# A change to a kernel

A Trainium2 kernel in Tile for eight cores. Each change is traced through the code before it is run; then its result is given, and at the end why.

## The inputs

From the reference program:

~~~python
kernel_name = 'mk_seq_preln_d1_jaxref_r2_9c740d'
~~~

The reference program's inputs, by name, type and shape, before any split over the cores:

~~~text
L0_attn_x: bfloat16 [8, 1024, 512]
L0_attn_W_DQ: bfloat16 [512, 128]
L0_attn_W_UQ: bfloat16 [128, 512]
L0_attn_W_QR: bfloat16 [128, 256]
L0_attn_W_DKV: bfloat16 [512, 128]
L0_attn_W_UK: bfloat16 [128, 512]
L0_attn_W_UV: bfloat16 [128, 512]
L0_attn_W_KR: bfloat16 [512, 16]
L0_attn_W_O: bfloat16 [512, 512]
L0_ffn_w_gate: bfloat16 [1408, 512]
L0_ffn_w_up: bfloat16 [1408, 512]
L0_ffn_w_down: bfloat16 [512, 1408]
~~~

## The kernel

This version passes the check below. Parts that the changes do not touch are left out, as marked.

~~~python
import ml_dtypes
import numpy as np
from concourse import mybir
BF = mybir.dt.bfloat16
F32 = mybir.dt.float32
U16 = mybir.dt.uint16
U32 = mybir.dt.uint32
ALU = mybir.AluOpType
ACTF = mybir.ActivationFunctionType
AX = mybir.AxisListType
CORES = ("core_a", "core_b", "hbm")
S, D, H, DH, DR = 1024, 512, 16, 32, 16
SCALE = 1.0 / float(np.sqrt(np.float32(48.0)))
MAXSUM = 0.99 * float(np.exp(80.0 * SCALE))
MINSUM = 0.005
PR = dict(prep=12.0, proj=[15.0, 30.0, 60.0], att=[18.0, 22.0, 30.0, 40.0, 52.0, 66.0, 82.0, 100.0], dp=1.3,
          ffn=[14.0, 18.0, 30.0, 42.0, 56.0, 72.0, 90.0, 110.0], cc=1.5, xt=2.0, qk=3.0, win=0.03,
          vh=[-1.0] * 8, vx=[-1.0] * 8, qh=[1.0] * 6 + [-1.0] * 2, qx=[1.0] * 6 + [-1.0] * 2, hm=[1.0] * 6 + [-1.0] * 2,
          x2=[-1.0] * 8, xn=[-1.0] * 8, xm=[-1.0] * 8, rope=[-1.0, 1.0, 1.0, 1.0])
def input_shard_spec():
    return {
        "L0_attn_x": (CORES, None, None),
        "L0_ffn_w_gate": ("hbm", ("core_a", "core_b")),
        "L0_ffn_w_up": ("hbm", ("core_a", "core_b")),
        "L0_ffn_w_down": (CORES, None),
    }
def _tables():
# ... lines 28 to 32 left out
    tq = np.concatenate([np.ones((32, S), np.float32), cs] * 2, 0)
# ... lines 34 to 38 left out
    ident = np.eye(128, dtype=np.float32)
# ... lines 40 to 47 left out
    bfc = np.zeros((128, 128 + 128 + 128 + 512 + S), np.float32)
    bfc[:, 896:] = 1.0 / (MINSUM * np.arange(1, S + 1, dtype=np.float32))
    bfc[:, 0:128] = ident
    bfc[:, 128:256] = np.tile(selk, (4, 1))
    bfc[:, 256:384] = onehot.transpose(1, 0, 2).reshape(128, 128)
    bfc[:, 384:896] = sel.transpose(1, 0, 2).reshape(128, 512)
    return tq, np.tile(cs, (4, 1)), bfc.astype(ml_dtypes.bfloat16)
class Buf:
    def __init__(self, gr, tag):
        self.gr, self.tag, self.tile, self.ops, self.first = gr, tag, None, [], None
    def __call__(self, dtype=None):
        t = self.tile
        return t if dtype is None else t[:].bitcast(dtype)
class Op:
    __slots__ = ("eng", "dur", "fn", "deps", "p", "acq", "bufs", "end", "n", "start", "lab", "why")
class Graph:
    CROSS, SAME = 0.2, {"P": 0.0, "A": 0.12, "D": 0.13, "G": 0.1, "S": 0.0}
    def __init__(self):
        self.lab = ""
        self.ops, self.wr, self.rd, self.tags, self.late, self.marks = [], {}, {}, {}, {}, {}
    def buf(self, tag):
        return Buf(self, tag)
    def mark(self, name):
        return self.marks.setdefault(name, ("mark", name))
    def op(self, eng, dur, fn, r=(), w=(), p=0.0, acq=()):
        o = Op()
        o.eng, o.dur, o.fn, o.p, o.acq, o.bufs, o.end, o.n, o.lab = eng, dur, fn, p, [], set(), None, len(self.ops), self.lab
        deps = set()
        for k in r:
            deps.update(self.wr.get(k, ()))
        for k in w:
            deps.update(self.wr.get(k, ()))
            deps.update(self.rd.get(k, ()))
        for k in r:
            self.rd.setdefault(k, []).append(o)
        for k in w:
            self.wr[k] = [o]
            self.rd[k] = []
        for k in list(r) + list(w) + list(acq):
            b = k if isinstance(k, Buf) else k[0]
            if isinstance(b, Buf) and b not in o.bufs:
                o.bufs.add(b)
                b.ops.append(o)
                if b.first is None:
                    b.first = o
                    o.acq.append(b)
                else:
                    deps.add(b.first)
        o.deps = [d for d in deps if d is not o]
        self.ops.append(o)
        return o
    def schedule(self):
        engs = "PADGS"
        free = {e: 0.0 for e in engs}
# ... lines 102 to 106 left out
        for o in self.ops:
            o.end = None
            need[o] = len(o.deps)
            for d in o.deps:
                succ[d].append(o)
            if not o.deps:
                avail[o.eng].append((o, 0.0, None))
        def ring_time(o):
            t, who = 0.0, None
            cnt = {}
            for b in o.acq:
# ... lines 118 to 120 left out
                if k >= 0:
                    if k >= len(h):
                        return None
                    for d in h[k].ops:
                        if d.end is None:
                            return None
                        if d.end + self.CROSS > t:
                            t, who = d.end + self.CROSS, ("ring " + b.tag, d)
            return t, who
        for _ in range(len(self.ops)):
            best = None
            for e in engs:
                ready = []
                for x in avail[e]:
                    rt = ring_time(x[0]) if x[0].acq else (0.0, None)
                    if rt is not None:
                        ready.append((max(free[e], x[1], rt[0]), x, rt))
                if ready:
                    lim = min(x[0] for x in ready) + PR["win"]
                    eb = min((x for x in ready if x[0] <= lim), key=lambda x: (x[1][0].p, x[1][0].n))
                    if best is None or eb[0] < best[0]:
                        best = eb
            assert best is not None, "no op can run"
            t, x, rt = best
            o, td, who = x
            o.why = ("eng", self.prev.get(o.eng))
            if t > free[o.eng]:
                o.why = ("dep", who) if td >= rt[0] else rt[1]
            o.start, o.end = t, t + o.dur
            self.prev[o.eng] = o
            if o.eng != "S":
                free[o.eng] = o.end
            for b in o.acq:
                hist[b.tag].append(b)
            avail[o.eng].remove(x)
            out.append(o)
            for q in succ[o]:
                need[q] -= 1
                if need[q] == 0:
                    tq, w = 0.0, None
                    for d in q.deps:
                        y = d.end + (self.SAME[q.eng] if d.eng == q.eng else self.CROSS)
                        if y > tq:
                            tq, w = y, d
                    avail[q.eng].append((q, tq, w))
        self.span = max(o.end for o in out)
        return out
    def show(self):
        for e in "PADG":
            b = [0.0] * 40
            for o in self.ops:
                if o.eng == e:
                    x = o.start
                    while x < o.end:
                        k = int(x // 10)
                        y = min(o.end, 10 * k + 10)
                        b[k] += y - x
                        x = y + 1e-9
            print("PREDICTED", e, " ".join(f"{10 * v:3.0f}" for v in b[:int(self.span // 10) + 1]))
    def emit(self, o):
        for b in o.acq:
            pool, shape, dt, n = self.tags[b.tag]
            pool = pool or self.late[b.tag][0]
            b.tile = pool.tile(shape, dt, name=b.tag + str(o.n), tag=b.tag)
        o.fn()
def kernel(tc, ins, outs):
    nc = tc.nc
    out = outs[0]
    V, SC, G, PE = nc.vector, nc.scalar, nc.gpsimd, nc.tensor
    tq_np, cs_np, bfc_np = _tables()
    tq_d = nc.inline_tensor(tq_np)
    cs_d = nc.inline_tensor(cs_np)
    bfc_d = nc.inline_tensor(bfc_np)
    import contextlib
    with contextlib.ExitStack() as st:
# ... lines 196 to 205 left out
        xt = cst.tile([128, 8, 512], BF, name="xt")
        xv = ins["L0_attn_x"][:, :, :].rearrange("o (t p) d -> p (o t) d", p=128)
        nc.sync.dma_start(out=xt[:, 0:2, :], in_=xv[:, 0:2, :])
        wdq = cst.tile([128, 4, 128], BF, name="wdq")
        wdkv = cst.tile([128, 4, 128], BF, name="wdkv")
        wkr0 = cst.tile([128, 4, 16], BF, name="wkr0")
        wuq0 = cst.tile([128, 512], BF, name="wuq0")
        wqr0 = cst.tile([128, 256], BF, name="wqr0")
        wuk0 = cst.tile([128, 512], BF, name="wuk0")
        wuv = cst.tile([128, 512], BF, name="wuv")
        wo = cst.tile([128, 4, 512], BF, name="wo")
        tq = cst.tile([128, S], F32, name="tq")
        cst32 = cst.tile([128, S], F32, name="cst32")
        bfc = cst.tile([128, 896 + S], BF, name="bfc")
        kview = lambda n: ins[n][:, :].rearrange("(c p) m -> p c m", p=128)
        wn = wq1.tile([128, 2112], BF, name="wn")
        gv = lambda n: ins[n][:, :].rearrange("(i p) k -> p i k", p=64)
        wn_g = wn[:, 0:1408].rearrange("p (i k) -> p i k", k=128)
        half = lambda d, t, k: nc.sync.dma_start(out=t[:, 256 * k:256 * k + 256], in_=d[:, 256 * k:256 * k + 256])
        nc.scalar.dma_start(out=wn_g[0:64], in_=gv("L0_ffn_w_gate"))
        nc.sync.dma_start(out=wn_g[64:128], in_=gv("L0_ffn_w_up"))
        nc.scalar.dma_start(out=wn[0:64, 1408:2112], in_=ins["L0_ffn_w_down"][:, 0:704])
        nc.sync.dma_start(out=wn[64:128, 1408:2112], in_=ins["L0_ffn_w_down"][:, 704:1408])
        nc.scalar.dma_start(out=bfc[:, 0:896], in_=bfc_d[:, 0:896])
        nc.sync.dma_start(out=wdq[:], in_=kview("L0_attn_W_DQ"))
        nc.scalar.dma_start(out=wdkv[:], in_=kview("L0_attn_W_DKV"))
        nc.gpsimd.dma_start(out=wkr0[:], in_=kview("L0_attn_W_KR"))
        half(cs_d, cst32, 0)
        nc.sync.dma_start(out=wuq0[:], in_=ins["L0_attn_W_UQ"][:, :])
        nc.sync.dma_start(out=wqr0[:], in_=ins["L0_attn_W_QR"][:, :])
        nc.sync.dma_start(out=wuk0[:], in_=ins["L0_attn_W_UK"][:, :])
        half(tq_d, tq, 0)
        nc.sync.dma_start(out=wuv[:], in_=ins["L0_attn_W_UV"][:, :])
        for c in range(1, 4):
            nc.sync.dma_start(out=xt[:, 2 * c:2 * c + 2, :], in_=xv[:, 2 * c:2 * c + 2, :])
            half(cs_d, cst32, c)
            half(tq_d, tq, c)
            if c == 1:
                nc.sync.dma_start(out=wo[:], in_=kview("L0_attn_W_O"))
        nc.sync.dma_start(out=bfc[:, 896:], in_=bfc_d[:, 896:])
        ident = bfc[:, 0:128]
        selk = bfc[:, 128:256]
        onehot = lambda g: bfc[:, 256 + 32 * g:288 + 32 * g]
        sel = lambda g: bfc[:, 384 + 128 * g:512 + 128 * g]
        mhalf = cst.tile([128, 2], F32, name="mhalf")
        V.memset(mhalf[:], -0.5)
        okay = cst.tile([128, 128], BF, name="okay")
        oks = cst.tile([128, 1], BF, name="oks")
        okall = cst.tile([128, 8, 1], BF, name="okall")
        bad = cst.tile([1, 1], mybir.dt.int32, name="bad")
        okay1 = cst.tile([128, 1], BF, name="okay1")
        cnt = cst.tile([1, 1], F32, name="cnt")
        G.memset(okay[:], 1.0)
        G.memset(okay1[:], 1.0)
        wkr = cst.tile([128, 4, 32], BF, name="wkr")
        wqp = cst.tile([128, 16, 64], BF, name="wqp")
        wkp = cst.tile([128, 16, 64], BF, name="wkp")
        G.memset(wkp[:], 0.0)
        kT = cst.tile([128, 8, S], BF, name="kT")
        vS = cst.tile([128, 8, 512], BF, name="vS")
        mine = wq1.tile([128, 2112], BF, name="mine")
        wq = wn
        allw = cst.tile([128, 8, 2112], BF, name="allw")
        opened = []
        class Cur:
            g = None
            def __getattr__(self, k):
                return getattr(Cur.g, k)
            def __setattr__(self, k, v):
                setattr(Cur.g, k, v)
        gr = Cur()
        op = lambda *a, **k: Cur.g.op(*a, **k)
        B = lambda tag: Cur.g.buf(tag)
        TAGS = {
# ... lines 280 to 282 left out
        }
        for n, shape, dt, k in (
                ("xn", [128, 512], BF, 2), ("xnT", [128, 4, 256], BF, 2), ("cT", [128, 512], BF, 2), ("krp", [128, 256], BF, 2),
                ("qb", [128, 512], BF, 2), ("qT", [128, 8, 256], BF, 2), ("osb", [128, 4, 128], BF, 4), ("usb", [128, 128], F32, 2),
                ("rec", [128, 128], BF, 4), ("oT", [128, 4, 128], BF, 3), ("x2", [128, 512], F32, 4), ("ob", [128, 512], BF, 2),
                ("xq", [128, 512], BF, 4), ("xqT", [128, 4, 128], BF, 3), ("h", [128, 1408], BF, 3), ("hT", [128, 11, 128], BF, 2),
                ("th", [128, 352], BF, 3), ("us", [128, 352], BF, 3), ("vx", [128, 512], BF, 2), ("mx", [128, 512], BF, 3),
                ("vh", [128, 704], BF, 3), ("mh", [128, 704], BF, 3), ("am", [128, 44], F32, 3), ("sc", [128, 44], BF, 3),
                ("ri", [128, 44], BF, 3)):
            TAGS[n] = (pools[k], shape, dt, k)
        TAGS["ev"] = (None, [128, 8, 512], BF, 2)
        def new_graph():
            Cur.g = Graph()
            gr.tags = TAGS
            gr.late["ev"] = opened
        new_graph()
        pe = lambda cols: cols / 1950.0
        dv = lambda n, x=1: 0.065 + n / (960.0 * x)
        ac = lambda n: 0.05 + n * 0.000833
        def setup_weights(p):
            KR, QP, KP = gr.mark("wkr"), gr.mark("wqp"), gr.mark("wkp")
            def swap_pairs(dst, src, w, p):
                d = dst.rearrange("p h (i t) -> p h i t", t=2)
                s = src.rearrange("p h (i t) -> p h i t", t=2)
                op("G", 0.4, lambda: G.tensor_scalar_mul(out=d[:, :, :, 0], in0=s[:, :, :, 1], scalar1=-1.0), w=[w], p=p)
                op("G", 0.2, lambda: G.tensor_copy(out=d[:, :, :, 1], in_=s[:, :, :, 0]), w=[w], p=p)
            op("G", 0.2, lambda: G.tensor_copy(out=wkr[:, :, 0:16], in_=wkr0[:]), r=[gr.mark("wkr0")], w=[KR], p=p)
            swap_pairs(wkr[:, :, 16:32], wkr0[:], KR, p)
            op("G", 0.6, lambda: G.tensor_copy(out=wqp[:, :, 0:32], in_=wuq0[:].rearrange("p (h d) -> p h d", d=32)),
               r=[gr.mark("wload")], w=[QP], p=p)
            qr0 = wqr0[:].rearrange("p (h d) -> p h d", d=16)
            op("G", 0.35, lambda: G.tensor_copy(out=wqp[:, :, 32:48], in_=qr0), w=[QP], p=p)
            swap_pairs(wqp[:, :, 48:64], qr0, QP, p)
            op("G", 0.6, lambda: G.tensor_copy(out=wkp[:, :, 0:32], in_=wuk0[:].rearrange("p (h d) -> p h d", d=32)), w=[KP], p=p)
        def layernorm(src, dst, rd, wr, pool, p):
            st6, mv, ve, rs = B("st6"), B("mv"), B("ve"), B("rs")
            op("D", 0.6, lambda: V.bn_stats(out=st6()[:], in_=src()), r=rd, w=[st6], p=p)
            op("D", 0.08, lambda: V.bn_aggr(out=mv()[:], in_=st6()[:]), r=[st6], w=[mv], p=p)
            op("D", 0.07, lambda: V.tensor_scalar_add(out=ve()[:], in0=mv()[:, 1:2], scalar1=1e-5), r=[mv], w=[ve], p=p)
            op("G", 0.35, lambda: G.tensor_tensor(out=rs()[:], in0=ve()[:], in1=mhalf[:, 0:1], op=ALU.pow), r=[ve], w=[rs], p=p)
            if pool:
                op("G", 0.15, lambda: G.scalar_tensor_tensor(out=ve()[:], in0=mv()[:, 0:1], scalar=-1.0, in1=rs()[:], op0=ALU.mult, op1=ALU.mult),
                   r=[mv, rs], w=[ve], p=p)
                op("G", 0.63, lambda: G.tensor_scalar(out=dst(), in0=src(), scalar1=rs()[:, 0:1], scalar2=ve()[:, 0:1],
                                                      op0=ALU.mult, op1=ALU.add), r=rd + [rs, ve], w=[wr], p=p)
            else:
                op("D", dv(512, 2), lambda: V.tensor_scalar(out=dst(), in0=src(), scalar1=mv()[:, 0:1], scalar2=rs()[:, 0:1],
                                                            op0=ALU.subtract, op1=ALU.mult), r=rd + [mv, rs], w=[wr], p=p)
        TAGS["sm"] = (pools[6], [128, 2], F32, 6)
        TAGS["c1"], TAGS["c2"] = (pools[1], [128, 128], BF, 1), (pools[1], [128, 128], BF, 1)
        for n, shape in (("st6", [128, 6]), ("mv", [128, 2]), ("ve", [128, 1]), ("rs", [128, 1])):
            TAGS[n] = (pools[6], shape, F32, 6)
        def project(ci, p):
            gr.lab = f"proj{ci}"
            c0 = 256 * ci
            xnT, cT, krp, qT = B("xnT"), B("cT"), B("krp"), B("qT")
            qTs[ci] = qT
            for t in range(2):
                src = lambda t=t: xt[:, 2 * ci + t, :]
                xn, ab = B("xn"), B("ab")
                layernorm(src, lambda xn=xn: xn()[:], [gr.mark(("x", ci))], xn, PR["xn"][2 * ci + t] > 0, p)
                def tr(xn=xn, ab=ab):
                    pt = ab(BF)[:, 0:512].rearrange("p (c q) -> p c q", c=4)
                    for c in range(4):
                        PE.transpose(pt[:, c, :], xn()[:, 128 * c:128 * c + 128], ident)
                op("P", pe(512), tr, r=[xn, gr.mark("ident")], w=[ab], p=p + 1)
                op("A", ac(512), lambda ab=ab, t=t: SC.copy(out=xnT()[:, :, 128 * t:128 * t + 128],
                   in_=ab(BF)[:, 0:512].rearrange("p (c q) -> p c q", c=4)), r=[ab], w=[(xnT, t)], p=p + 1)
            rx = [(xnT, 0), (xnT, 1)]
            ab1, ab2 = B("ab"), B("ab")
            def mm_c():
                for c in range(4):
                    PE.matmul(ab1()[:, 0:256], wdq[:, c, :], xnT()[:, c, :], start=(c == 0), stop=(c == 3))
                for c in range(4):
                    PE.matmul(ab1()[:, 256:512], wdkv[:, c, :], xnT()[:, c, :], start=(c == 0), stop=(c == 3))
            def mm_kr():
                for c in range(4):
                    PE.matmul(ab2()[32 * c:32 * c + 32, 0:256], wkr[:, c, :], xnT()[:, c, :], start=True, stop=True)
            op("P", pe(2048), mm_c, r=rx + [gr.mark("wdq")], w=[ab1], p=p + 2)
            op("A", ac(512), lambda: SC.copy(out=cT()[:], in_=ab1()[:]), r=[ab1], w=[cT], p=p + 2)
            op("P", pe(256) + 0.1, mm_kr, r=rx + [gr.mark("wkr")], w=[ab2], p=p + 2)
            op("D", dv(256), lambda: V.tensor_tensor(out=krp()[:], in0=ab2()[:, 0:256], in1=cst32[:, c0:c0 + 256], op=ALU.mult),
               r=[ab2, gr.mark(("tq", ci))], w=[krp], p=p + 2)
            for i, pr in enumerate((0, 2, 4, 6)):
                pi = p + 3 + 1.5 * i
                abq, abk, qb = B("ab"), B("ab"), B("qb")
                def mm_q(abq=abq, pr=pr):
                    for z in range(2):
                        PE.matmul(abq()[:, 256 * z:256 * z + 256], wqp[:, 2 * (pr + z):2 * (pr + z) + 2, :], cT()[:, 0:256],
                                  start=True, stop=True)
                def mm_k(abk=abk, pr=pr):
                    for z in range(2):
                        o = abk()[:, 256 * z:256 * z + 256]
                        PE.matmul(o, wkp[:, 2 * (pr + z):2 * (pr + z) + 2, :], cT()[:, 256:512], start=True, stop=False)
                        PE.matmul(o, selk, krp()[:], start=False, stop=True)
                def rope(abq=abq, pr=pr):
                    V.tensor_tensor(out=qT()[:, pr:pr + 2, :], in0=abq()[:].rearrange("p (z q) -> p z q", z=2),
                                    in1=tq[:, c0:c0 + 256].unsqueeze(1).to_broadcast([128, 2, 256]), op=ALU.mult)
                op("P", pe(512), mm_q, r=[cT, gr.mark("wqp")], w=[abq], p=pi)
                if PR["rope"][ci] <= 0:
                    op("D", dv(512), rope, r=[abq, gr.mark(("tq", ci))], w=[(qT, i)], p=pi)
                else:
                    op("A", ac(512), lambda abq=abq, qb=qb: SC.copy(out=qb()[:], in_=abq()[:]), r=[abq], w=[qb], p=pi)
                    op("G", 1.03, lambda qb=qb, pr=pr: G.tensor_tensor(
                        out=qT()[:, pr:pr + 2, :], in0=qb()[:].rearrange("p (z q) -> p z q", z=2),
                        in1=tq[:, c0:c0 + 256].unsqueeze(1).to_broadcast([128, 2, 256]), op=ALU.mult), r=[qb], w=[(qT, i)], p=pi)
# ... lines 389 to 413 left out
                        def qk(sp=sp, pr=pr, js=js, j0=j0):
                            for j in js:
                                for a in range(2):
                                    PE.matmul(sp()[:, a, 128 * (j - j0):128 * (j - j0) + 128],
                                              kT[64 * a:64 * a + 64, pr, 128 * j:128 * j + 128],
                                              qT()[64 * a:64 * a + 64, pr, 128 * t:128 * t + 128], start=True, stop=True)
                        def mask(pb=pb, w=w):
                            blk = pb()[:, :, w - 128:w]
                            G.affine_select(out=blk, in_=blk, pattern=[[0, 2], [1, 128]], base=0,
                                            channel_multiplier=-1, compare_op=ALU.is_ge, fill=0.0)
# ... lines 424 to 430 left out
                    def av(pbs=pbs, js=js, j0=j0, g=g):
                        for j in js:
                            for what in range(2):
                                for r in range(4):
                                    h = 4 * g + r
                                    rhs = pbs[r // 2]()[:, r % 2, 128 * (j - j0):128 * (j - j0) + 128]
                                    if what == 0:
                                        PE.matmul(po()[32 * r:32 * r + 32, 128 * g:128 * g + 128], vS[:, j, 32 * h:32 * h + 32], rhs,
                                                  start=(j == 0), stop=(j == i), skip_group_check=True)
                                    else:
                                        PE.matmul(pu()[32 * r:32 * r + 32, :], onehot(g), rhs,
                                                  start=(j == 0 and g == 0), stop=(j == i and g == 3), skip_group_check=True)
# ... lines 443 to 446 left out
            def recip():
                with nc.allow_low_precision(reason="softmax normaliser in bf16"):
                    V.reciprocal(out=rec()[:], in_=usb()[:])
            op("D", 0.87, recip, r=[usb], w=[rec], p=p - 5)
            c1, c2, mk = B("c1"), B("c2"), gr.mark("okay")
            op("G", 0.33, lambda: G.tensor_scalar(out=c1()[:], in0=rec()[:], scalar1=1.0 / MAXSUM, scalar2=1.0, op0=ALU.is_ge, op1=ALU.mult),
               r=[rec], w=[c1], p=p + 20)
            op("D", 0.13, lambda: V.tensor_tensor(out=c2()[:], in0=rec()[:], in1=bfc[:, 896 + 128 * i:1024 + 128 * i], op=ALU.is_le),
               r=[rec], w=[c2], p=p + 20)
            op("G", 0.28, lambda: G.tensor_tensor(out=c1()[:], in0=c1()[:], in1=c2()[:], op=ALU.mult), r=[c2], w=[c1], p=p + 20)
            op("G", 0.28, lambda: G.tensor_tensor(out=okay[:], in0=okay[:], in1=c1()[:], op=ALU.mult), r=[c1], w=[mk], p=p + 20)
        def agree(p):
            ab = B("ab")
            op("D", 0.35, lambda: V.tensor_reduce(out=oks[:], in_=okay[:], op=ALU.min, axis=AX.X), r=[gr.mark("okay")], w=[gr.mark("oks")], p=p)
            def share():
                with tc.collective(replica_groups=[list(range(8))], shared_outs=[okall[:]], sems=1) as cc:
                    (rv,) = cc.sems
                    cc.remote_dma_broadcast_einops(okall[:], oks[:], remote_sem=rv, repeat="R p f -> S p R f")
                    cc.wait_inc(rv, 16, acquire=[okall[:]])
# ... lines 466 to 469 left out
            def count():
                V.tensor_reduce(out=cnt[:], in_=ab()[0:1, 0:8], op=ALU.add, axis=AX.X)
                V.tensor_scalar(out=bad[:], in0=cnt[:], scalar1=-1.0, scalar2=1024.0, op0=ALU.mult, op1=ALU.add)
            op("D", 0.25, count, r=[ab], w=[gr.mark("bad")], p=p + 12)
        def attention_safe(i):
# ... lines 475 to 477 left out
            for g in range(4):
                for r in range(4):
# ... lines 480 to 483 left out
                    sp, p_, pT, ab = B("s"), B("pb"), B("pb"), B("ab")
                    mx, nb, rs = B("sm"), B("sm"), B("sm")
                    scs = [B("pb") for _ in parts]
                    def qk(sp=sp, parts=parts, pr=pr, a=a):
                        for z, (k0, w) in enumerate(parts):
                            PE.matmul(sp()[:, z, 0:w], qT()[64 * a:64 * a + 64, pr, 128 * t:128 * t + 128],
                                      kT[64 * a:64 * a + 64, pr, k0:k0 + w], start=True, stop=True)
                    op("P", 0.5, qk, r=[(qT, g)] + [gr.mark(("kT", u, g)) for u in range(ci + 1)], w=[sp])
                    f32 = lambda b: b(F32)[:].rearrange("p a k -> p (a k)")
                    for z, (k0, w) in enumerate(parts):
                        def clip(z=z, w=w, sp=sp, sc=scs[z]):
                            V.tensor_scalar(out=f32(sc)[:, 0:w], in0=sp()[:, z, 0:w], scalar1=-80.0, scalar2=80.0,
                                            op0=ALU.max, op1=ALU.min)
                        def top(z=z, w=w, sc=scs[z], mx=mx):
                            V.tensor_reduce(out=mx()[:, z:z + 1], in_=f32(sc)[:, 0:w], op=ALU.max, axis=AX.X)
                        op("D", 0.6, clip, r=[sp], w=[scs[z]])
                        if k0 + w == nk:
                            def mask(w=w, sc=scs[z]):
                                blk = f32(sc)[:, w - 128:w]
                                G.affine_select(out=blk, in_=blk, pattern=[[-1, 128]], base=0, channel_multiplier=1,
                                                compare_op=ALU.is_ge, fill=-1e30)
                            op("G", 0.5, mask, w=[scs[z]])
                        op("D", 0.6, top, r=[scs[z]], w=[mx])
                    def bias(mx=mx, nb=nb, n=len(parts)):
                        V.tensor_reduce(out=nb()[:, 0:1], in_=mx()[:, 0:n], op=ALU.max, axis=AX.X)
                        V.tensor_scalar_mul(out=nb()[:, 0:1], in0=nb()[:, 0:1], scalar1=-SCALE)
                    op("D", 0.3, bias, r=[mx], w=[nb])
                    flat = lambda b: b()[:].rearrange("p a k -> p (a k)")
                    for z, (k0, w) in enumerate(parts):
                        op("A", 0.5, lambda z=z, k0=k0, w=w, sc=scs[z], nb=nb, p_=p_: SC.activation(
                            out=flat(p_)[:, k0:k0 + w], in_=f32(sc)[:, 0:w], func=ACTF.Exp, bias=nb()[:, 0:1], scale=SCALE),
                            r=[scs[z], nb], w=[p_])
                    def norm(p_=p_, rs=rs, nk=nk):
                        V.tensor_reduce(out=rs()[:, 0:1], in_=flat(p_)[:, 0:nk], op=ALU.add, axis=AX.X)
                        V.reciprocal(out=rs()[:, 0:1], in_=rs()[:, 0:1])
                        V.tensor_scalar_mul(out=flat(p_)[:, 0:nk], in0=flat(p_)[:, 0:nk], scalar1=rs()[:, 0:1])
                    op("D", 1.5, norm, w=[p_, rs])
                    def tr(p_=p_, ab=ab, nk=nk):
                        for k in range(0, nk, 128):
                            PE.transpose(ab(BF)[:, k:k + 128], flat(p_)[:, k:k + 128], ident)
                    op("P", 0.5, tr, r=[p_], w=[ab])
                    op("A", 0.9, lambda ab=ab, pT=pT, nk=nk: SC.copy(out=flat(pT)[:, 0:nk], in_=ab(BF)[:, 0:nk]), r=[ab], w=[pT])
                    def av(po=po, pT=pT, nk=nk, r=r, g=g, h=h):
                        for k in range(0, nk, 128):
                            PE.matmul(po()[32 * r:32 * r + 32, 128 * g:128 * g + 128], vS[:, k // 128, 32 * h:32 * h + 32],
                                      flat(pT)[:, k:k + 128], start=(k == 0), stop=(k + 128 == nk))
                    op("P", 0.5, av, r=[pT] + [gr.mark(("v", u, i)) for u in range(ci + 1) for z in range(2)], w=[po])
            op("A", 0.5, lambda: SC.copy(out=osb()[:], in_=po()[:].rearrange("p (g q) -> p g q", g=4)), r=[po], w=[osb])
        def prep_weights(p):
            gr.lab = "prep"
            wqm = []
            for (f0, f1) in ((0, 768), (768, 1408), (1408, 2112)):
                n = f1 - f0
                nb = n // 16
                am = wq1.tile([128, nb], F32, name=f"wam{f0}")
                sc = wq1.tile([128, nb], F32, name=f"wsc{f0}")
                ri = wq1.tile([128, nb], F32, name=f"wri{f0}")
                v = wq1.tile([128, n], F32, name=f"wv{f0 // 1408}", tag="wv" + str(f0 == 768))
                m = wq1.tile([128, n], F32, name=f"wm{f0}", tag="wm" + str(f0 == 768))
                k = gr.mark(("wp", f0 == 768))
                e16 = lambda t: t.rearrange("p (b e) -> p b e", e=16)
                wn_ = wn[:, f0:f1]
                def fin(v=v, sc=sc, f0=f0, f1=f1, n=n, nb=nb):
                    if f0 < 1408:
                        G.tensor_tensor(out=wq[:, f0:f1].rearrange("p (i e b) -> p i b e", e=16, b=8),
                                        in0=v[:].rearrange("p (i b e) -> p i b e", e=16, b=8),
                                        in1=sc[:].rearrange("p (i b) -> p i b", b=8).unsqueeze(3).to_broadcast([128, n // 128, 8, 16]),
                                        op=ALU.mult)
                    else:
                        G.tensor_tensor(out=wq[:, 1408:2112].rearrange("p (e b) -> p b e", e=16), in0=e16(v[:]),
                                        in1=sc[:].unsqueeze(2).to_broadcast([128, 44, 16]), op=ALU.mult)
                D = lambda x, f, **kw: op("D", dv(n, x), f, w=[k], p=p, **kw)
                D(1, lambda am=am, wn_=wn_: V.tensor_reduce(out=am[:], in_=e16(wn_), op=ALU.max, axis=AX.X, apply_absolute_value=True),
                  r=[gr.mark("wn")])
                D(16, lambda am=am, sc=sc: V.tensor_scalar(out=sc[:], in0=am[:], scalar1=1.0 / 6.0, scalar2=1e-12, op0=ALU.mult, op1=ALU.max))
                D(2.5, lambda ri=ri, sc=sc: V.reciprocal(out=ri[:], in_=sc[:]))
                D(16, lambda ri=ri: V.tensor_scalar_mul(out=ri[:], in0=ri[:], scalar1=1.0 - 2.0 ** -21))
                op("G", 0.1 + n * 0.002, lambda v=v, ri=ri, wn_=wn_, nb=nb: G.tensor_tensor(
                    out=e16(v[:]), in0=e16(wn_), in1=ri[:].unsqueeze(2).to_broadcast([128, nb, 16]), op=ALU.mult), w=[k], p=p)
                D(2, lambda v=v, m=m: V.tensor_scalar(out=m[:].bitcast(U32), in0=v[:].bitcast(U32), scalar1=0x7F800000, scalar2=0x00400000,
                                                      op0=ALU.bitwise_and, op1=ALU.bitwise_or))
                D(2, lambda m=m: V.tensor_scalar(out=m[:], in0=m[:], scalar1=1.5, scalar2=float(2 ** 22), op0=ALU.max, op1=ALU.mult))
                D(1, lambda v=v, m=m: V.tensor_tensor(out=v[:], in0=v[:], in1=m[:], op=ALU.add))
                D(1, lambda v=v, m=m: V.tensor_tensor(out=v[:], in0=v[:], in1=m[:], op=ALU.subtract))
                op("G", 0.1 + n * 0.002, fin, w=[k, gr.mark(("wq", f0))], p=p)
                wqm.append(gr.mark(("wq", f0)))
            mm = gr.mark("mine")
            for (i0, i1) in ((0, 6), (6, 11)):
                n = i1 - i0
                ab = B("ab")
                def tr(i0=i0, i1=i1, ab=ab):
                    for i in range(i0, i1):
                        PE.transpose(ab(BF)[:, 128 * (i - i0):128 * (i - i0) + 128], wq[:, 128 * i:128 * i + 128], ident)
                op("P", pe(128 * n), tr, r=[wqm[0 if i0 == 0 else 1]], w=[ab], p=p)
                for gu in range(2):
                    def cp(gu=gu, i0=i0, i1=i1, n=n, ab=ab):
                        src = ab(BF)[:, 0:128 * n].rearrange("p (i f) -> p i f", f=128)[:, :, 64 * gu:64 * gu + 64]
                        dst = mine[:, 704 * gu:704 * gu + 704].rearrange("p (e i b) -> p i b e", e=16, b=4)[:, i0:i1]
                        SC.copy(out=dst, in_=src.rearrange("p i (b e) -> p i b e", e=16))
                    op("A", ac(64 * n), cp, r=[ab], w=[(mm, (i0, gu))], p=p)
            wd = wq[:, 1408:2112]
            lo, hi = ident[0:64, 0:64], ident[64:128, 64:128]
            ab0, ab1 = B("ab"), B("ab")
            bl = lambda ab: ab(BF)[:, 0:384].rearrange("p (q m) -> p q m", m=64)
            def tr_d():
                p0, p1 = bl(ab0), bl(ab1)
                for q in range(5):
                    PE.transpose(p0[:, q, :], wd[0:64, 128 * q:128 * q + 128], lo)
                PE.transpose(p0[0:64, 5, :], wd[0:64, 640:704], lo)
                for q in range(5):
                    PE.transpose(p1[:, 1 + q, :], wd[64:128, 64 + 128 * q:192 + 128 * q], hi)
                PE.transpose(p1[64:128, 0, :], wd[64:128, 0:64], hi)
            op("P", pe(1024), tr_d, r=[wqm[2]], w=[ab0, ab1], p=p)
            def cp_d():
                md = mine[:, 1408:2112].rearrange("p (q m) -> p q m", m=64)
                p0, p1 = bl(ab0), bl(ab1)
                SC.copy(out=md[:, 0:5, :], in_=p0[:, 0:5, :])
                SC.copy(out=md[0:64, 5, :], in_=p0[0:64, 5, :])
                SC.copy(out=md[:, 6:11, :], in_=p1[:, 1:6, :])
                SC.copy(out=md[64:128, 5, :], in_=p1[64:128, 0, :])
            op("A", 0.9, cp_d, r=[ab0, ab1], w=[(mm, "d")], p=p)
            def gather(lo_, hi_, last):
                def f():
                    with tc.collective(replica_groups=[list(range(8))], shared_outs=[allw[:, :, lo_:hi_]], sems=1) as cc:
                        (rv,) = cc.sems
                        cc.remote_dma_broadcast_einops(allw[:, :, lo_:hi_], mine[:, lo_:hi_], remote_sem=rv, repeat="R p f -> S p R f")
                        cc.wait_inc(rv, 16, acquire=[allw[:, :, lo_:hi_]])
                    if last:
                        wq1_cm.__exit__(None, None, None)
                        opened.append(st.enter_context(tc.sbuf_pool(name="evp", bufs=2, reuse_waits="tile")))
                return f
            op("G", 0.4, gather(0, 1408, False), r=[(mm, (0, 0)), (mm, (0, 1)), (mm, (6, 0)), (mm, (6, 1))], w=[gr.mark("gath")], p=p)
            op("S", 9.5, lambda: None, r=[gr.mark("gath")], w=[gr.mark("allw")], p=p)
            op("G", 0.4, gather(1408, 2112, True), r=[(mm, "d")], w=[gr.mark("gath"), gr.mark("opened")], p=p)
            op("S", 14.0, lambda: None, r=[gr.mark("gath")], w=[gr.mark("alld")], p=p)
        def quant(dst, key, o, b, vt, mt, mul, p, vp, qp):
            n = o * 16 * b
            am, sc, ri, v, m = B("am"), B("sc"), B("ri"), B(vt), B(mt)
            f3 = lambda t: t[:, 0:o * b].rearrange("p (o b) -> p o b", o=o)
            f4 = lambda t: t.rearrange("p (o e b) -> p o e b", e=16, b=b)
            bc = lambda t: f3(t).unsqueeze(2).to_broadcast([128, o, 16, b])
            def rcp():
                with nc.allow_low_precision(reason="block scale in bf16"):
                    V.reciprocal(out=ri()[:, 0:o * b], in_=am()[:, 0:o * b])
            op("D", dv(n), lambda: V.tensor_reduce(out=f3(am()), in_=f4(dst()).rearrange("p o e b -> p o b e"), op=ALU.max, axis=AX.X,
                                                   apply_absolute_value=True), r=[key], w=[am], p=p)
            op("D", 0.09, lambda: V.tensor_scalar(out=am()[:, 0:o * b], in0=am()[:, 0:o * b], scalar1=1.0 / 6.0, scalar2=1e-12 / mul,
                                                  op0=ALU.mult, op1=ALU.max), w=[am], p=p)
            op("D", 0.065 + 0.0062 * o * b, rcp, r=[am], w=[ri], p=p)
            M1, e1, d1 = (G, "G", 0.03 + 0.00195 * n) if vp else (V, "D", dv(n, 2))
            op(e1, d1, lambda: M1.tensor_tensor(out=f4(v()[:]), in0=f4(dst()), in1=bc(ri()), op=ALU.mult), r=[key, ri], w=[v], p=p)
            op("G", 0.15, lambda: G.tensor_scalar(out=sc()[:, 0:o * b], in0=am()[:, 0:o * b], scalar1=mul, scalar2=0.0,
                                                  op0=ALU.mult, op1=ALU.add), r=[am], w=[sc], p=p)
            op("D", dv(n, 4), lambda: V.tensor_scalar(out=m()[:].bitcast(U16), in0=v()[:].bitcast(U16), scalar1=0x7F80, scalar2=0x0040,
                                                      op0=ALU.bitwise_and, op1=ALU.bitwise_or), r=[v], w=[m], p=p)
            op("D", dv(n, 4), lambda: V.tensor_scalar(out=m()[:], in0=m()[:], scalar1=1.5, scalar2=64.0, op0=ALU.max, op1=ALU.mult),
               w=[m], p=p)
            op("D", dv(n, 2), lambda: V.tensor_tensor(out=v()[:], in0=v()[:], in1=m()[:], op=ALU.add), r=[m], w=[v], p=p)
            op("D", dv(n, 2), lambda: V.tensor_tensor(out=v()[:], in0=v()[:], in1=m()[:], op=ALU.subtract), r=[m], w=[v], p=p)
            ME = G if qp else V
            op("G" if qp else "D", 0.03 + 0.00195 * n if qp else dv(n, 2), lambda: ME.tensor_tensor(
                out=f4(dst()), in0=f4(v()[:]), in1=bc(sc()), op=ALU.mult), r=[v, sc], w=[key], p=p)
        nord = lambda t: t.rearrange("p (c b e) -> p c b e", e=16, b=8)
        kord = lambda t: t.rearrange("p (c e b) -> p c b e", e=16, b=8)
        def ffn(k, p):
# ... lines 649 to 651 left out
            if True:
                if rec is None:
                    op("D", dv(512), lambda: V.tensor_copy(out=oT()[:], in_=osb()[:]), r=[osb], w=[oT])
                else:
                    abr = B("ab")
                    def spread():
                        for g in range(4):
                            PE.matmul(abr()[:, 128 * g:128 * g + 128], sel(g), rec()[:], start=True, stop=True)
                    op("P", pe(512), spread, r=[rec], w=[abr], p=p - 2)
                    op("D", dv(512), lambda: V.tensor_tensor(out=oT()[:], in0=abr()[:].rearrange("p (g q) -> p g q", g=4), in1=osb()[:], op=ALU.mult),
                       r=[abr, osb], w=[oT], p=p - 2)
                ab, x2, xq, xqT, h, hT, ob = B("ab"), B("x2"), B("xq"), B("xqT"), B("h"), B("hT"), B("ob")
                def wout(res, ab=ab):
                    for g in range(4):
                        PE.matmul(ab()[:], oT()[:, g, :], wo[:, g, :], start=(g == 0), stop=(g == 3 and not res))
                    if res:
                        PE.matmul(ab()[:], ident, xt[:, k, :], start=False, stop=True)
# ... lines 669 to 674 left out
                    op("D", dv(512), lambda ab=ab, x2=x2: V.tensor_tensor(
                        out=kord(x2()[:]), in0=nord(ab()[:]), in1=nord(xt[:, k, :]), op=ALU.add), r=[ab], w=[x2], p=pt)
# ... lines 677 to 679 left out
                def xtr(abx=abx, xq=xq):
                    for c in range(4):
                        PE.transpose(abx(BF)[:, 128 * c:128 * c + 128], xq()[:, 128 * c:128 * c + 128], ident)
# ... lines 683 to 686 left out
                for cc in range(4):
# ... lines 688 to 690 left out
                    if k == 7:
                        sg = B("s")
                        gs, us_ = (lambda sg=sg: sg()[:, 0, 0:352]), (lambda sg=sg: sg()[:, 1, 0:352])
                        bg, bu = (sg, "g"), (sg, "u")
                    else:
                        bg, bu = B("ab"), B("ab")
                        gs, us_ = (lambda b=bg: b()[:, 0:352]), (lambda b=bu: b()[:, 0:352])
                    def mm(dst, off, hf=hf, xqT=xqT):
                        for c in range(4):
                            PE.matmul(dst(), xqT()[:, c, :], allw[:, 2 * c + hf, off:off + 352], start=(c == 0), stop=(c == 3))
                    op("P", pe(1408), lambda gs=gs, o=o, mm=mm: mm(gs, o), r=[xqT, gr.mark("allw")], w=[bg], acq=[th, us], p=pt)
                    op("A", ac(352), lambda gs=gs, th=th: SC.activation(out=th()[:], in_=gs(), func=ACTF.Tanh, scale=0.5), r=[bg], w=[th], p=pt)
                    op("D", dv(352), lambda gs=gs, th=th: V.scalar_tensor_tensor(out=th()[:], in0=th()[:], scalar=1.0, in1=gs(), op0=ALU.add, op1=ALU.mult),
                       r=[bg], w=[th], p=pt)
                    op("P", pe(1408), lambda us_=us_, o=o, mm=mm: mm(us_, 704 + o), r=[xqT, gr.mark("allw")], w=[bu], p=pt + 0.1)
                    op("A", ac(352), lambda us_=us_, us=us: SC.copy(out=us()[:], in_=us_()), r=[bu], w=[us], p=pt + 0.1)
                    hp = PR["hm"][k] > 0
                    ME = G if hp else V
                    op("G" if hp else "D", 0.03 + 352 * 0.00195 if hp else dv(352, 2), lambda ME=ME, th=th, us=us, h=h, cc=cc: ME.tensor_tensor(
                        out=h()[:, 352 * cc:352 * cc + 352], in0=th()[:], in1=us()[:], op=ALU.mult), r=[th, us], w=[(h, hf)], p=pt)
                    if cc % 2 == 1:
                        quant(lambda h=h, hf=hf: h()[:, 704 * hf:704 * hf + 704], (h, hf), 1, 44, "vh", "mh", 0.5, pt, PR["vh"][k] > 0, PR["qh"][k] > 0)
                for z, (q0, q1) in enumerate(((0, 5), (5, 11))):
                    abh = B("ab")
                    def htr(abh=abh, q0=q0, q1=q1, h=h):
                        for q in range(q0, q1):
                            PE.transpose(abh(BF)[:, 128 * (q - q0):128 * (q - q0) + 128], h()[:, 128 * q:128 * q + 128], ident)
                    n = 128 * (q1 - q0)
                    op("P", pe(n), htr, r=[(h, 0), (h, 1)][:z + 1], w=[abh], p=pt)
                    op("A", ac(n), lambda abh=abh, q0=q0, q1=q1, hT=hT, n=n: SC.copy(
                        out=hT()[:, q0:q1, :], in_=abh(BF)[:, 0:n].rearrange("p (q f) -> p q f", f=128)), r=[abh], w=[(hT, z)], p=pt)
                for (m0, m1) in (((0, 4), (4, 8)) if k == 7 else ((0, 8),)):
                    abd, ev = B("ab"), B("ev")
                    n = 64 * (m1 - m0)
                    def down(q0, q1, abd=abd, hT=hT, m0=m0, m1=m1, n=n):
                        for q in range(q0, q1):
                            PE.matmul(abd()[:, 0:n].rearrange("p (r m) -> p r m", m=64), hT()[:, q, :],
                                      allw[:, m0:m1, 1408 + 64 * q:1472 + 64 * q], start=(q == 0), stop=(q == 10))
                    def res(abd=abd, x2=x2, ob=ob, m0=m0, m1=m1, n=n):
                        c = slice(m0 // 2, m1 // 2)
                        V.tensor_tensor(out=nord(ob()[:])[:, c], in0=abd()[:, 0:n].rearrange("p (c b e) -> p c b e", e=16, b=8),
                                        in1=kord(x2()[:])[:, c], op=ALU.add)
                    op("P", pe(5 * n), lambda down=down: down(0, 5), r=[(hT, 0), (hT, 1), gr.mark("alld")], w=[abd], p=pt)
                    op("P", pe(6 * n), lambda down=down: down(5, 11), r=[(hT, 0), (hT, 1)], w=[abd], p=pt - 1)
                    op("D", dv(n), res, r=[abd, x2], w=[(ob, m0)], p=pt - 5)
                    def send(ev=ev, ob=ob, m0=m0, n=n):
                        e, o_ = ev()[:, :, 0:n], ob()[:, 64 * m0:64 * m0 + n]
                        with tc.collective(replica_groups=[list(range(8))], shared_outs=[e], sems=1) as cc:
                            (rv,) = cc.sems
                            cc.remote_dma_broadcast_einops(e, o_, remote_sem=rv, repeat="R p f -> S p R f")
                            cc.wait_inc(rv, 16, acquire=[e])
                    def store(ev=ev, m0=m0, n=n):
                        r0 = 128 * k
                        nc.sync.dma_start(out=out[:, r0:r0 + 128, 64 * m0:64 * m0 + n].rearrange("r p d -> p r d"), in_=ev()[:, :, 0:n])
                    op("G", 0.3, send, r=[(ob, m0)], w=[ev], p=pt - 5)
                    op("S", 1.5 + 0.006 * n, lambda: None, r=[(ob, m0), ev], w=[ev], p=pt - 5)
                    op("S", 1.5 + 0.006 * n, store, r=[ev], p=pt - 5)
        qTs, recs = {}, {}
        for name, t in ((("x", 0), 3.0), ("wn", 5.5), ("ident", 6.2), ("wdq", 7.6), ("wkr0", 6.5), ("wload", 9.0), (("tq", 0), 10.0), (("x", 1), 11.0),
                        (("tq", 1), 12.0), (("x", 2), 15.0), (("tq", 2), 16.0), (("x", 3), 17.0), (("tq", 3), 18.0)):
            op("S", t, lambda: None, w=[gr.mark(name)])
        setup_weights(6.0)
        project(0, 0.0)
        prep_weights(PR["prep"])
        for i in range(8):
            if i % 2 == 0 and i < 6:
                project(i // 2 + 1, PR["proj"][i // 2])
            attention(i, PR["att"][i], PR["dp"])
            ffn(i, PR["ffn"][i])
        agree(PR["ffn"][7] + 10.0)
        E = mybir.EngineType
        ENG = {E.PE, E.Activation, E.DVE, E.Pool}
        order = gr.schedule()
        with tc.manual_schedule(engines=ENG):
            for o in order:
                gr.emit(o)
        failed = nc.values_load(bad[0:1, 0:1], min_val=0, max_val=1024)
        with tc.If(failed > 0):
            new_graph()
            for i in range(8):
                if i % 2 == 0:
# ... lines 772 to 777 left out
~~~

## The check

Each version is built for the chip and then run in the instruction-level simulator with its race detector on. The run must end, and the outputs must be finite and agree with the reference within bounds. A version can fail by a data race, a semaphore race, a deadlock, NaN or inf, wrong values, a read of memory that it has not written, or a refusal by the build. The simulator fills memory that was never written with NaN and refuses most reads of bytes that still belong to an earlier tile. Tile gives a tile its slot at its first write; tiles of one tag take their slots in the order in which the code first writes them, while other ready work may be reordered; a deadlock over slots is found when the kernel is built.

## Change 1, to the kernel above

~~~diff
--- before.py
+++ after.py
@@ -146,7 +146,7 @@
             o.why = ("eng", self.prev.get(o.eng))
             if t > free[o.eng]:
                 o.why = ("dep", who) if td >= rt[0] else rt[1]
-            o.start, o.end = t, t + o.dur
+            o.start, o.end = t, t + o.dur * (1.6 if o.eng == "P" and t < 16.0 else 1.0)
             self.prev[o.eng] = o
             if o.eng != "S":
                 free[o.eng] = o.end
@@ -224,9 +224,9 @@
         half = lambda d, t, k: nc.sync.dma_start(out=t[:, 256 * k:256 * k + 256], in_=d[:, 256 * k:256 * k + 256])
         nc.scalar.dma_start(out=wn_g[0:64], in_=gv("L0_ffn_w_gate"))
         nc.sync.dma_start(out=wn_g[64:128], in_=gv("L0_ffn_w_up"))
-        nc.scalar.dma_start(out=wn[0:64, 1408:2112], in_=ins["L0_ffn_w_down"][:, 0:704])
+        nc.scalar.dma_start(out=bfc[:, 0:896], in_=bfc_d[:, 0:896])
+        nc.sync.dma_start(out=wn[0:64, 1408:2112], in_=ins["L0_ffn_w_down"][:, 0:704])
         nc.sync.dma_start(out=wn[64:128, 1408:2112], in_=ins["L0_ffn_w_down"][:, 704:1408])
-        nc.scalar.dma_start(out=bfc[:, 0:896], in_=bfc_d[:, 0:896])
         nc.sync.dma_start(out=wdq[:], in_=kview("L0_attn_W_DQ"))
         nc.scalar.dma_start(out=wdkv[:], in_=kview("L0_attn_W_DKV"))
         nc.gpsimd.dma_start(out=wkr0[:], in_=kview("L0_attn_W_KR"))
@@ -313,13 +313,14 @@
             qr0 = wqr0[:].rearrange("p (h d) -> p h d", d=16)
             op("G", 0.35, lambda: G.tensor_copy(out=wqp[:, :, 32:48], in_=qr0), w=[QP], p=p)
             swap_pairs(wqp[:, :, 48:64], qr0, QP, p)
-            op("G", 0.6, lambda: G.tensor_copy(out=wkp[:, :, 0:32], in_=wuk0[:].rearrange("p (h d) -> p h d", d=32)), w=[KP], p=p)
+            op("G", 0.6, lambda: G.tensor_copy(out=wkp[:, :, 0:32], in_=wuk0[:].rearrange("p (h d) -> p h d", d=32)),
+               r=[gr.mark("wload")], w=[KP], p=p)
         def layernorm(src, dst, rd, wr, pool, p):
             st6, mv, ve, rs = B("st6"), B("mv"), B("ve"), B("rs")
             op("D", 0.6, lambda: V.bn_stats(out=st6()[:], in_=src()), r=rd, w=[st6], p=p)
             op("D", 0.08, lambda: V.bn_aggr(out=mv()[:], in_=st6()[:]), r=[st6], w=[mv], p=p)
             op("D", 0.07, lambda: V.tensor_scalar_add(out=ve()[:], in0=mv()[:, 1:2], scalar1=1e-5), r=[mv], w=[ve], p=p)
-            op("G", 0.35, lambda: G.tensor_tensor(out=rs()[:], in0=ve()[:], in1=mhalf[:, 0:1], op=ALU.pow), r=[ve], w=[rs], p=p)
+            op("G", 0.5, lambda: G.tensor_tensor(out=rs()[:], in0=ve()[:], in1=mhalf[:, 0:1], op=ALU.pow), r=[ve], w=[rs], p=p)
             if pool:
                 op("G", 0.15, lambda: G.scalar_tensor_tensor(out=ve()[:], in0=mv()[:, 0:1], scalar=-1.0, in1=rs()[:], op0=ALU.mult, op1=ALU.mult),
                    r=[mv, rs], w=[ve], p=p)
@@ -545,16 +546,13 @@
                 wn_ = wn[:, f0:f1]
                 def fin(v=v, sc=sc, f0=f0, f1=f1, n=n, nb=nb):
                     if f0 < 1408:
-                        G.tensor_tensor(out=wq[:, f0:f1].rearrange("p (i e b) -> p i b e", e=16, b=8),
-                                        in0=v[:].rearrange("p (i b e) -> p i b e", e=16, b=8),
-                                        in1=sc[:].rearrange("p (i b) -> p i b", b=8).unsqueeze(3).to_broadcast([128, n // 128, 8, 16]),
-                                        op=ALU.mult)
+                        G.tensor_tensor(out=e16(wq[:, f0:f1]), in0=e16(v[:]), in1=sc[:].unsqueeze(2).to_broadcast([128, nb, 16]), op=ALU.mult)
                     else:
-                        G.tensor_tensor(out=wq[:, 1408:2112].rearrange("p (e b) -> p b e", e=16), in0=e16(v[:]),
+                        V.tensor_tensor(out=wq[:, 1408:2112].rearrange("p (e b) -> p b e", e=16), in0=e16(v[:]),
                                         in1=sc[:].unsqueeze(2).to_broadcast([128, 44, 16]), op=ALU.mult)
                 D = lambda x, f, **kw: op("D", dv(n, x), f, w=[k], p=p, **kw)
                 D(1, lambda am=am, wn_=wn_: V.tensor_reduce(out=am[:], in_=e16(wn_), op=ALU.max, axis=AX.X, apply_absolute_value=True),
-                  r=[gr.mark("wn")])
+                  r=[gr.mark(("wn", f0))])
                 D(16, lambda am=am, sc=sc: V.tensor_scalar(out=sc[:], in0=am[:], scalar1=1.0 / 6.0, scalar2=1e-12, op0=ALU.mult, op1=ALU.max))
                 D(2.5, lambda ri=ri, sc=sc: V.reciprocal(out=ri[:], in_=sc[:]))
                 D(16, lambda ri=ri: V.tensor_scalar_mul(out=ri[:], in0=ri[:], scalar1=1.0 - 2.0 ** -21))
@@ -565,7 +563,10 @@
                 D(2, lambda m=m: V.tensor_scalar(out=m[:], in0=m[:], scalar1=1.5, scalar2=float(2 ** 22), op0=ALU.max, op1=ALU.mult))
                 D(1, lambda v=v, m=m: V.tensor_tensor(out=v[:], in0=v[:], in1=m[:], op=ALU.add))
                 D(1, lambda v=v, m=m: V.tensor_tensor(out=v[:], in0=v[:], in1=m[:], op=ALU.subtract))
-                op("G", 0.1 + n * 0.002, fin, w=[k, gr.mark(("wq", f0))], p=p)
+                if f0 < 1408:
+                    op("G", 0.1 + n * 0.002, fin, w=[k, gr.mark(("wq", f0))], p=p)
+                else:
+                    op("D", dv(n), fin, w=[k, gr.mark(("wq", f0))], p=p)
                 wqm.append(gr.mark(("wq", f0)))
             mm = gr.mark("mine")
             for (i0, i1) in ((0, 6), (6, 11)):
@@ -573,7 +574,8 @@
                 ab = B("ab")
                 def tr(i0=i0, i1=i1, ab=ab):
                     for i in range(i0, i1):
-                        PE.transpose(ab(BF)[:, 128 * (i - i0):128 * (i - i0) + 128], wq[:, 128 * i:128 * i + 128], ident)
+                        PE.transpose(ab(BF)[:, 128 * (i - i0):128 * (i - i0) + 128],
+                                     wq[:, 128 * i:128 * i + 128].rearrange("p (b e) -> p e b", e=16), ident)
                 op("P", pe(128 * n), tr, r=[wqm[0 if i0 == 0 else 1]], w=[ab], p=p)
                 for gu in range(2):
                     def cp(gu=gu, i0=i0, i1=i1, n=n, ab=ab):
@@ -746,8 +748,9 @@
                     op("S", 1.5 + 0.006 * n, lambda: None, r=[(ob, m0), ev], w=[ev], p=pt - 5)
                     op("S", 1.5 + 0.006 * n, store, r=[ev], p=pt - 5)
         qTs, recs = {}, {}
-        for name, t in ((("x", 0), 3.0), ("wn", 5.5), ("ident", 6.2), ("wdq", 7.6), ("wkr0", 6.5), ("wload", 9.0), (("tq", 0), 10.0), (("x", 1), 11.0),
-                        (("tq", 1), 12.0), (("x", 2), 15.0), (("tq", 2), 16.0), (("x", 3), 17.0), (("tq", 3), 18.0)):
+        for name, t in ((("x", 0), 2.7), (("wn", 0), 5.2), (("wn", 768), 5.2), ("ident", 5.9), (("wn", 1408), 6.3), ("wdq", 7.8), ("wkr0", 4.5),
+                        ("wload", 9.2), (("tq", 0), 9.6), (("x", 1), 10.8), (("tq", 1), 11.6), (("x", 2), 14.0), (("tq", 2), 14.8),
+                        (("x", 3), 15.6), (("tq", 3), 16.4)):
             op("S", t, lambda: None, w=[gr.mark(name)])
         setup_weights(6.0)
         project(0, 0.0)
~~~

### Trace

1. The hunks, in order.
 - `schedule`: `o.end` for a "P" op starting before 16.0 uses `o.dur * 1.6`. It touches predicted times, and through them the emission order.
 - DMA block: the `bfc[:, 0:896]` load moves up on the scalar queue. The `wn[0:64, 1408:2112]` load moves from scalar to sync.
 - `setup_weights`: the `wkp` copy gains `r=[gr.mark("wload")]`.
 - `layernorm`: the modelled duration of the `pow` op goes from 0.35 to 0.5.
 - `fin`: for `f0 < 1408` it writes `wq` in natural (b e) order. For 1408 the instruction moves from `G` to `V`.
 - The mark "wn" becomes `("wn", f0)`, and the op for `fin` is "G" or "D" accordingly.
 - `tr`: the transpose reads `wq` through `rearrange("p (b e) -> p e b", e=16)`.
 - The arrival-time list: times change and "wn" is split into three marks.

2. Schedule hunk. Can the factor 1.6 emit an op before one it depends on? An op enters `avail` only when `need[q] == 0`, and `need` falls only when a dependency is appended to `out`. The times choose among ready ops and never break that order. The assignment keeps `o.end` non-None, so the test `if d.end is None: return None` behaves as before.

3. Could the new order produce a cycle over slots? `ring_time` returns None until every op of the earlier holder has an end, so a new holder is emitted only after all users of the old one. Part of `ring_time` is left out, but the loop `for d in h[k].ops` is printed. For a tag with k slots, the next first write therefore follows every access of the holder it replaces in emission order. A wait points only backwards in that order, which gives no cycle. If nothing were ready, the `assert best is not None` would fire. Slower P ops change when an op finishes, not whether it finishes, although the different order does give a different sequence of slot holders.

4. DMA hunk. Who writes `wn` and `bfc` now? `wn` has four parts: rows 0:64 columns 0:1408 (scalar), rows 64:128 columns 0:1408 (sync), rows 0:64 columns 1408:2112 (now sync), and rows 64:128 of the same columns (sync). All four are still written, each once. `bfc[:, 0:896]` is written on scalar and `bfc[:, 896:]` later on sync. Both precede every reader in the code. The Trainium skill's page on DMA says that queue order does not give completion order, so the readers need semaphore waits. Tile draws those from the accesses to the tiles, whichever queue issues the DMA. No read moves ahead of its load in program order, since all loads are issued before `manual_schedule`.

5. `wkp` hunk. Mark "wload" is written by the "S" op in the list, with time 9.2. `setup_weights` is called after that loop, so `self.wr` holds the writer. The `G.memset(wkp[:], 0.0)` is issued before the graph runs, so columns 32:64 of each head stay zero. The extra dependency only delays the copy. The `pow` duration is a number for the model.

6. Marks. Does each `("wn", f0)` read have a writer? The loop over `(0, 768), (768, 1408), (1408, 2112)` reads ("wn", 0), ("wn", 768) and ("wn", 1408), and the new list contains exactly those three. `gr.mark("wn")` has no other printed use. The left-out lines of `prep_weights`' neighbours could contain one, but a mark without a writer adds no dependency, and the data wait comes from Tile.

7. `fin`, first trip: f0=0, n=768, nb=48. `out=e16(wq[:, 0:768])` is [128, 48, 16]. `in0=e16(v[:])` is the same and `in1` is `sc[:]` of [128, 48] broadcast to [128, 48, 16]. Middle trip: n=640, nb=40, and the shapes agree. Operands are F32 in SBUF with a bf16 output in SBUF, so GpSimd never meets PSUM. The bytes written are the same range as before. `nb` and `sc` are bound as defaults; `e16` is looked up late, but every iteration defines the same lambda.

8. `fin`, last trip: f0=1408 on `V`. The output is `wq[:, 1408:2112].rearrange("p (e b) -> p b e", e=16)`, of shape [128, 44, 16]. The inputs are `v` and a broadcast `sc`, both starting in partition 0. The Trainium skill's VectorE page warns of two SBUF inputs in different start quadrants; here both start in quadrant 0. Is its neighbour on the engine safe? The op before it is `v = v - m` on V, a same-engine read-after-write that page says needs a semaphore. Tile tracks the write to `v` and supplies the wait.

9. Does `v` change hands safely? f0=0 and f0=1408 share the tag "wvFalse". Their ops all write the mark `("wp", False)`, so `fin` for 0 is emitted before any op of 1408. The second tile's first write follows the first tile's last read. The 1408 `fin` still writes `k`, so the chain is intact with the engine changed. `dv(n)` takes x=1 and is defined.

10. Is the permutation kept? Before: column `128*i + 8*e + b` of `wq` held value (i, b, e), and the transpose read columns in sequence, so output partition `8*e + b` got (i, b, e). Now column `128*i + 16*b + e` holds (i, b, e), and the transpose reads it as "p e b". Index `8*e + b` of that view has e outer and b inner, at column `16*b + e`. For e=0, b=1 it reads column 16, value (0, 1, 0), and places it at output partition 1. Before, partition 1 was column 1, also e=0, b=1. For i=5, e=15, b=7 both read column 127 of the block. The result in `ab` is identical, so `cp` with its 64-column halves per `gu` needs no change.

11. Is the transpose operand legal? `in_` has shape [128, 16, 8], steps 1 and 16 elements, bf16. Partitions come from dim 0, and the later dims stay within a row: the largest offset is 127 inside the 128 columns. The Trainium skill's SBUF page describes an operand as a start address with `step_elem`/`num_elem` pairs, up to four dims. So two free dims fit the encoding. The kernel also passes a three-dim stationary operand elsewhere, `wqp[:, 2 * (pr + z):2 * (pr + z) + 2, :]`, although that one is contiguous. Might the build want two dims in a transpose? The Trainium skill does not say, and no printed line shows such a check. This stays a residual risk. The output `ab(BF)[:, ...128]` remains unit-step, even length and 4-byte aligned, so the two-byte pairing rule for transposes holds.

12. Are reads of `wq` ordered? `tr` for blocks 0 to 5 reads mark ("wq", 0), and 768 is 6 × 128, so columns 0:768 suffice. Blocks 6 to 10 read ("wq", 768). `tr_d` reads `wqm[2]`, whose mark the D op now writes. All three lie ahead of the last `gather`, which closes the pool through `r=[(mm, "d")]` and the earlier "gath" write. No access to a `wq1` tile can be emitted after `wq1_cm.__exit__`.

13. Weighing. The timing hunks, the DMA move and the marks leave every data dependency in place, and the new layout is undone exactly by the new transpose view. The riskiest new access is the strided three-dim `in_` of the transpose. Its value is closed by `"p (b e) -> p e b"` against `e16(wq[:, f0:f1])`, leaving only a possible build refusal of the operand's form. The forecast is a pass.

Verdict before the run: it passes the check (chance of passing: 85 in 100).

### Result

The version was refused by the build.

~~~text
AssertionError: matmul: the stationary operand (lhsT) lowers to [[2112, 128], [1, 16], [16, 8]], which must be a [K, M] pattern with exactly one free dimension (got 3 dims including the partition dim); slice or rearrange lhsT so its free dims merge (the compiler back end: "RHS AP can only have one free dimension")
~~~

## Trying a fix

The message refuses a stationary operand of [[2112, 128], [1, 16], [16, 8]]. That is `wq[:, 128 * i:128 * i + 128].rearrange("p (b e) -> p e b", e=16)` in `tr` of `prep_weights`: 2112 is the row of `wn`, 16 values of e step 1, 8 values of b step 16. These two free dims do not merge, and lhsT may have only one. The change's new view in `tr` set it off; step 11 left this possibility open. `wqp[:, 2 * (pr + z):2 * (pr + z) + 2, :]` is contiguous and merges. A repair can give the transpose plain columns already in (e b) order. Undoing only the view would misplace the weights. `fin` can keep a unit-step output by gathering `v` in (i e b) order, leaving `tr` and `cp` with the old layout.

~~~diff
--- before.py
+++ after.py
@@ -547,5 +547,8 @@
                 def fin(v=v, sc=sc, f0=f0, f1=f1, n=n, nb=nb):
                     if f0 < 1408:
-                        G.tensor_tensor(out=e16(wq[:, f0:f1]), in0=e16(v[:]), in1=sc[:].unsqueeze(2).to_broadcast([128, nb, 16]), op=ALU.mult)
+                        G.tensor_tensor(out=wq[:, f0:f1].rearrange("p (i e b) -> p i e b", e=16, b=8),
+                                        in0=v[:].rearrange("p (i b e) -> p i e b", e=16, b=8),
+                                        in1=sc[:].rearrange("p (i b) -> p i b", b=8).unsqueeze(2).to_broadcast([128, n // 128, 16, 8]),
+                                        op=ALU.mult)
                     else:
                         V.tensor_tensor(out=wq[:, 1408:2112].rearrange("p (e b) -> p b e", e=16), in0=e16(v[:]),
@@ -575,6 +578,5 @@
                 def tr(i0=i0, i1=i1, ab=ab):
                     for i in range(i0, i1):
-                        PE.transpose(ab(BF)[:, 128 * (i - i0):128 * (i - i0) + 128],
-                                     wq[:, 128 * i:128 * i + 128].rearrange("p (b e) -> p e b", e=16), ident)
+                        PE.transpose(ab(BF)[:, 128 * (i - i0):128 * (i - i0) + 128], wq[:, 128 * i:128 * i + 128], ident)
                 op("P", pe(128 * n), tr, r=[wqm[0 if i0 == 0 else 1]], w=[ab], p=p)
                 for gu in range(2):
~~~

The stationary operand becomes 128 adjacent columns, one free dim. Column 128*i + 8*e + b again holds v at 128*i + 16*b + e times sc at 8*i + b, as before the change. The new `in0` and `in1` have four dims with the partition, like the operands in `quant`; shapes agree for n=768 and n=640. No space or slot changes. What remains is a fault in another hunk that the refusal hid, such as the 1408 `fin` on `V`, which looks sound. Chance of passing: 90 in 100.

The patched version passed the check.

The pass confirms that one free dim in `tr`, with `fin` gathering `v` in (i e b) order, satisfies the build and keeps the values; the patched version was not run on a chip. The patch cures the fault for the check. It gives up the natural (b e) layout of `wq` for `f0 < 1408`. The 1408 `fin` on `V` and the other hunks passed together with it; no run tested them alone.

## Why change 1 failed

The deciding rule is that the data operand of `PE.transpose` is the stationary operand, which must have exactly one free dim. Two free dims merge only if the outer step equals the inner step times the inner count; here the outer step is 1 and 16 × 8 = 128. The rule comes from the build's message. Before the change, `fin` wrote `wq` in (i e b) order, so `tr` could read a plain slice.

On a chip. The build refuses this version, so no program exists and nothing reaches a chip.

The trace in hindsight. Step 11 went wrong. It reached the deciding operand and concluded "So two free dims fit the encoding", taken from the general operand form on the SBUF page, without checking whether the two free dims of this stationary operand merge into one. It did ask whether the build might limit the dims of a transpose, but left that open as a residual risk. It cited `wqp[:, 2 * (pr + z):2 * (pr + z) + 2, :]` as a three-dim stationary operand and noted itself that it is contiguous: that slice has steps 64 and 1 with inner count 64, so it merges into one free dim of 128 and gives no support.

Every stationary operand printed in the kernel before the change is a slice that merges, and the earlier `fin` wrote in scattered order so that `tr` could read unit-step columns; both hinted at the limit. Step 13 named the refusal as the residual risk and still forecast a pass. The permutation arithmetic of step 10 holds, and the patched version keeps the same order at the transpose's input by another route. Step 8 placed the warning on start quadrants correctly.

To carry over. When a change replaces a plain slice with a rearranged view as the data operand of a TensorE transpose or as a matmul's stationary operand, write out its steps and counts and check that the free dims merge into one (outer step equals inner step times inner count).
